# Attention block order paired by query block, with table-driven scheduling of query loads, output projection, accumulation and gating

A Trainium2 kernel in Tile, reviewed for correctness before it was run.

## The reference

~~~python
import numpy as np
import jax
import jax.numpy as jnp
def _softmax(x, axis=-1):
    return jax.nn.softmax(x, axis=axis)
def _gelu(x):
    return jax.nn.gelu(x, approximate=True)
def _silu(x):
    return jax.nn.silu(x)
def _sigmoid(x):
    return jax.nn.sigmoid(x)
def _layernorm(x, axis=-1, eps=1e-05):
    m = jnp.mean(x, axis=axis, keepdims=True)
    v = jnp.var(x, axis=axis, keepdims=True)
    return (x - m) / jnp.sqrt(v + eps)
def _scatter_add(tgt, idx, src, axis=0):
    return tgt.at[idx].add(src)
def _segment_sum(src, seg, n):
    return jax.ops.segment_sum(src, seg, n)
kernel_name = 'mk_recurrent_d1_jaxref_r8_622ddb'
def setup_inputs(seed: int=0):
    np.random.seed(seed)
    _w = jnp.asarray
    def _L0_attn_setup():
        import jax, jax.numpy as jnp
        import numpy as np
        import math
        B, S, DM = (1, 256, 512)
        H, HKV, HD = (32, 8, 128)
        EPS = 1e-06
        NEG_INF = -1e+30
        def _alibi_slopes(n_heads: int) -> np.ndarray:
            start = 2 ** (-2 ** (-(math.log2(n_heads) - 3)))
            return np.array([start * start ** i for i in range(n_heads)], dtype=np.float32)
        def _rmsnorm(t, w):
            tf = t.astype(jnp.float32)
            inv = jax.lax.rsqrt(jnp.mean(tf * tf, axis=-1, keepdims=True) + EPS)
            return (tf * inv * w).astype(t.dtype)
        key = jax.random.key(seed)
        ks = jax.random.split(key, 5)
        std = 0.02
        return {'x': jax.random.normal(ks[0], (B, S, DM), dtype=jnp.float32), 'Wq': jax.random.normal(ks[1], (H * HD, DM), dtype=jnp.float32) * std, 'Wk': jax.random.normal(ks[2], (HKV * HD, DM), dtype=jnp.float32) * std, 'Wv': jax.random.normal(ks[3], (HKV * HD, DM), dtype=jnp.float32) * std, 'Wo': jax.random.normal(ks[4], (H * HD, DM), dtype=jnp.float32).T * (std / math.sqrt(2 * 32)), 'q_norm_w': jnp.ones((HD,), dtype=jnp.float32), 'k_norm_w': jnp.ones((HD,), dtype=jnp.float32)}
    _L0_attn_in = _L0_attn_setup()
    def _L0_ffn_setup():
        import jax, jax.numpy as jnp
        import numpy as np
        GROUP_SIZE = 128
        def dequantize(imatrix, scales, zeros, group_size, out_dtype):
            rs = jnp.repeat(scales, group_size, axis=0)
            rz = jnp.repeat(zeros, group_size, axis=0)
            return ((imatrix.astype(rs.dtype) - rz.astype(rs.dtype)) * rs).astype(out_dtype)
        key = jax.random.key(seed)
        ks = jax.random.split(key, 10)
        H, I, G = (512, 1792, GROUP_SIZE)
        B, S = (4, 256)
        x = jax.random.normal(ks[0], (B, S, H), dtype=jnp.float32)
        gate_w = jax.random.randint(ks[1], (H, I), 0, 16, dtype=jnp.int32)
        gate_z = jax.random.randint(ks[2], (H // G, I), 0, 16, dtype=jnp.int32)
        gate_s = jax.random.uniform(ks[3], (H // G, I), dtype=jnp.float32) * 0.01
        up_w = jax.random.randint(ks[4], (H, I), 0, 16, dtype=jnp.int32)
        up_z = jax.random.randint(ks[5], (H // G, I), 0, 16, dtype=jnp.int32)
        up_s = jax.random.uniform(ks[6], (H // G, I), dtype=jnp.float32) * 0.01
        down_w = jax.random.randint(ks[7], (I, H), 0, 16, dtype=jnp.int32)
        down_z = jax.random.randint(ks[8], (I // G, H), 0, 16, dtype=jnp.int32)
        down_s = jax.random.uniform(ks[9], (I // G, H), dtype=jnp.float32) * 0.01
        return {'x': x, 'gate_w': gate_w, 'gate_z': gate_z, 'gate_s': gate_s, 'up_w': up_w, 'up_z': up_z, 'up_s': up_s, 'down_w': down_w, 'down_z': down_z, 'down_s': down_s}
    _L0_ffn_in = _L0_ffn_setup()
    _d = {'L0_attn_x': _L0_attn_in['x'], 'L0_attn_Wq': _L0_attn_in['Wq'], 'L0_attn_Wk': _L0_attn_in['Wk'], 'L0_attn_Wv': _L0_attn_in['Wv'], 'L0_attn_Wo': _L0_attn_in['Wo'], 'L0_attn_q_norm_w': _L0_attn_in['q_norm_w'], 'L0_attn_k_norm_w': _L0_attn_in['k_norm_w'], 'L0_ffn_gate_w': _L0_ffn_in['gate_w'], 'L0_ffn_gate_z': _L0_ffn_in['gate_z'], 'L0_ffn_gate_s': _L0_ffn_in['gate_s'], 'L0_ffn_up_w': _L0_ffn_in['up_w'], 'L0_ffn_up_z': _L0_ffn_in['up_z'], 'L0_ffn_up_s': _L0_ffn_in['up_s'], 'L0_ffn_down_w': _L0_ffn_in['down_w'], 'L0_ffn_down_z': _L0_ffn_in['down_z'], 'L0_ffn_down_s': _L0_ffn_in['down_s']}
    _x0 = _d['L0_attn_x']
    _d['L0_attn_x'] = jax.random.normal(jax.random.fold_in(jax.random.key(seed), 1), (1, 1024, 512), dtype=_x0.dtype)
    del _x0
    return _d
def reference(L0_attn_x, L0_attn_Wq, L0_attn_Wk, L0_attn_Wv, L0_attn_Wo, L0_attn_q_norm_w, L0_attn_k_norm_w, L0_ffn_gate_w, L0_ffn_gate_z, L0_ffn_gate_s, L0_ffn_up_w, L0_ffn_up_z, L0_ffn_up_s, L0_ffn_down_w, L0_ffn_down_z, L0_ffn_down_s):
    def _L0_attn_ref(x, Wq, Wk, Wv, Wo, q_norm_w, k_norm_w):
        import jax, jax.numpy as jnp
        import numpy as np
        import math
        B, S, DM = (1, 256, 512)
        H, HKV, HD = (32, 8, 128)
        EPS = 1e-06
        NEG_INF = -1e+30
        def _alibi_slopes(n_heads: int) -> np.ndarray:
            start = 2 ** (-2 ** (-(math.log2(n_heads) - 3)))
            return np.array([start * start ** i for i in range(n_heads)], dtype=np.float32)
        def _rmsnorm(t, w):
            tf = t.astype(jnp.float32)
            inv = jax.lax.rsqrt(jnp.mean(tf * tf, axis=-1, keepdims=True) + EPS)
            return (tf * inv * w).astype(t.dtype)
        b, s, _ = x.shape
        G = H // HKV
        q = (x @ Wq.T).reshape(b, s, H, HD).transpose(0, 2, 1, 3)
        k = (x @ Wk.T).reshape(b, s, HKV, HD).transpose(0, 2, 1, 3)
        v = (x @ Wv.T).reshape(b, s, HKV, HD).transpose(0, 2, 1, 3)
        q = _rmsnorm(q, q_norm_w)
        k = _rmsnorm(k, k_norm_w)
        qg = q.reshape(b, HKV, G, s, HD)
        scores = jnp.einsum('bkgqd,bksd->bkgqs', qg, k) / math.sqrt(HD)
        slopes = jnp.asarray(_alibi_slopes(H)).reshape(HKV, G)
        pos = jnp.arange(s, dtype=jnp.float32)
        rel = pos[None, :] - pos[:, None]
        bias = jnp.where(rel > 0, NEG_INF, slopes[:, :, None, None] * rel)
        attn = jax.nn.softmax(scores + bias[None], axis=-1)
        out = jnp.einsum('bkgqs,bksd->bkgqd', attn, v)
        out = out.reshape(b, H, s, HD).transpose(0, 2, 1, 3).reshape(b, s, H * HD)
        return out @ Wo.T
    def _L0_ffn_ref(x, gate_w, gate_z, gate_s, up_w, up_z, up_s, down_w, down_z, down_s):
        import jax, jax.numpy as jnp
        import numpy as np
        GROUP_SIZE = 128
        def dequantize(imatrix, scales, zeros, group_size, out_dtype):
            rs = jnp.repeat(scales, group_size, axis=0)
            rz = jnp.repeat(zeros, group_size, axis=0)
            return ((imatrix.astype(rs.dtype) - rz.astype(rs.dtype)) * rs).astype(out_dtype)
        dt = x.dtype
        gate_proj = dequantize(gate_w, gate_s, gate_z, GROUP_SIZE, dt)
        up_proj = dequantize(up_w, up_s, up_z, GROUP_SIZE, dt)
        down_proj = dequantize(down_w, down_s, down_z, GROUP_SIZE, dt)
        gate = jax.nn.silu(jnp.dot(x, gate_proj))
        up = jnp.dot(x, up_proj)
        return jnp.dot(gate * up, down_proj)
    x = L0_attn_x
    xn = _layernorm(x, axis=-1)
    s = _L0_attn_ref(xn, L0_attn_Wq, L0_attn_Wk, L0_attn_Wv, L0_attn_Wo, L0_attn_q_norm_w, L0_attn_k_norm_w)
    g = _silu(_L0_ffn_ref(xn, L0_ffn_gate_w, L0_ffn_gate_z, L0_ffn_gate_s, L0_ffn_up_w, L0_ffn_up_z, L0_ffn_up_s, L0_ffn_down_w, L0_ffn_down_z, L0_ffn_down_s))
    x = x + s * g
    return x
_drawn_inputs = setup_inputs
def setup_inputs(seed=0):
    import zlib
    import numpy as np
    out = dict(_drawn_inputs(seed))
    spreads = {'L0_attn_q_norm_w': (1.0, 0.6), 'L0_attn_k_norm_w': (1.0, 0.6)}
    factors = {'L0_attn_Wq': 8.0,
     'L0_attn_Wk': 8.0,
     'L0_attn_Wv': 5.924,
     'L0_attn_Wo': 5.873,
     'L0_ffn_gate_s': 8.0,
     'L0_ffn_up_s': 8.0,
     'L0_ffn_down_s': 8.0}
    for name, (base, spread) in spreads.items():
        noise = np.random.default_rng([zlib.crc32(name.encode()), seed]).standard_normal(out[name].shape)
        drawn = base * np.exp(spread * noise) if base else spread * noise
        out[name] = jnp.asarray(drawn.astype(out[name].dtype))
    for name, factor in factors.items():
        out[name] = (out[name] * factor).astype(out[name].dtype)
    return out
~~~

## The kernel before

This version passed the check below.

Parts that the change does not touch are left out, as marked.

~~~python
import math
from contextlib import ExitStack
import numpy as np
import concourse.bass as bass
import concourse.tile as tile
from concourse import mybir
from concourse.masks import make_identity
from concourse._compat import with_exitstack
F32 = mybir.dt.float32
F32R = mybir.dt.float32r
F16 = mybir.dt.float16
BF16 = mybir.dt.bfloat16
I32 = mybir.dt.int32
AF = mybir.ActivationFunctionType
ALU = mybir.AluOpType
AX = mybir.AxisListType
PSUM = bass.MemoryType.PSUM
DRAM = bass.MemoryType.DRAM
P = 128
S = 1024
DM = 512
H = 32
HKV = 8
NH = 4
HD = 128
FF = 1792
NI = FF // P
NT = S // P
HT = NT // 2
KT = DM // P
WARM = 40
QB = 256
NQT = QB // P
MAGIC = 0x5F3759DF
Q_SCALE = 2.0**11
P_SCALE = 2.0**14
V_SCALE = 2.0**14
X_SCALE = 2.0**4
W_SCALE = 2.0**14
FIRST_ORDER = (3, 2, 1, 0)
ORDER = (2, 3, 0, 1)
LAST_ORDER = (2, 3, 1, 0)
AV_LAG = 9
FINISH_BLOCK = 3
KEYS_BLOCK = 2
VALUES_BLOCK = 3
WO_SPLIT = 6
WO_SCALE = 8
WO_LOAD = 10
GATE_LOADS = [25, 26, 28, 30]
GATE_SUMS = [27, 28, 30, 31]
GATE_STEP = 2
PF_BUFS = 5
P16_BUFS = 5
_START = 2 ** (-(2 ** (-(math.log2(H) - 3))))
SLOPES = np.array([_START * _START**i for i in range(H)], dtype=np.float32)
STEEPER = [float(SLOPES[i]) / float(SLOPES[NH - 1]) for i in range(NH)]
@with_exitstack
def attention_gated_by_ffn_kernel(ctx, tc, x, gu_w, gu_z, gu_s, dn_w, dn_z, dn_s, wq, wkv, wo, qnw, knw, out):
    nc = tc.nc
    ve, se, ge, te, sp = nc.vector, nc.scalar, nc.gpsimd, nc.tensor, nc.sync
    const = ctx.enter_context(tc.tile_pool(name="const", bufs=1))
    dram = ctx.enter_context(tc.tile_pool(name="scratch", bufs=1, space=DRAM))
    psum = []
    def ps2(name):
        return psum[0].tile([P, 2, 512], F32, tag="s", name=name)
    def ps1(tag, name):
        return psum[0].tile([P, 512], F32, tag=tag, name=name)
    def rsqrt_seed(v, y):
        ve.tensor_scalar(y.bitcast(I32), v.bitcast(I32), 1, None, ALU.logical_shift_right)
        ve.tensor_scalar(y.bitcast(I32), y.bitcast(I32), -1, MAGIC, ALU.mult, ALU.add)
    def rsqrt(pool, v, y, name, meanwhile):
        t = pool.tile([P, v.shape[1]], F32, name=f"{name}_t")
# ... lines 74 to 77 left out
        ve.tensor_tensor(t, t, y, ALU.mult)
        ve.scalar_tensor_tensor(y, t, 1.5, y, ALU.add, ALU.mult)
    def split_r(src, hi, lo, meanwhile=lambda: None):
        se.copy(hi, src)
        meanwhile()
        ve.tensor_tensor(lo, src, hi.bitcast(F32) if hi.dtype == F32R else hi, ALU.subtract)
    def mm3(ps, lhs, rhs, first, last):
        (lh, ll), (rh, rl) = lhs, rhs
        te.matmul(ps, lhsT=lh, rhs=rh, start=first, stop=False)
        te.matmul(ps, lhsT=lh, rhs=rl, start=False, stop=False)
        te.matmul(ps, lhsT=ll, rhs=rh, start=False, stop=last)
    ident = const.tile([P, P], F32, name="ident")
    make_identity(nc, ident)
    ones_bf = const.tile([P, P], BF16, name="ones_bf")
    ve.memset(ones_bf, 1.0)
    rv = const.tile([P, HKV], F32, name="rv")
    swo = const.tile([P, HKV], F32, name="swo")
    swo16 = const.tile([P, HKV], BF16, name="swo16")
    sg = const.tile([P, HKV], F32, name="sg")
    isg = const.tile([P, HKV], F32, name="isg")
    rvs = const.tile([P, HKV], F32, name="rvs")
    wn = const.tile([P, HD], F32, name="wn")
    cs = const.tile([P, NH], F32, name="cs")
    rc = const.tile([P, 1], F32, name="rc")
    eps = const.tile([P, 3 * HKV // 2, NH], F32, name="eps")
    steep = const.tile([P, NH], F32, name="steep")
    for i in range(NH):
        ve.memset(steep[:, i : i + 1], (STEEPER[i] / Q_SCALE) ** 2)
    gsT = const.tile([P, NI, 2, KT], F32, name="gsT")
    kd = [dram.tile([P, 2, NT, 2 * HD], F16, name=f"kd{i}") for i in range(HKV // 2)]
    vd = [dram.tile([P, NT, 2 * HD], F16, name=f"vd{g}") for g in range(HKV)]
    qd = [dram.tile([NT, P, 2 * NH * HD], F16, name=f"qd{g}") for g in range(HKV)]
    ald = [dram.tile([1, 2 * HD], F32, name=f"ald{i}") for i in range(HKV // 2)]
    gd = dram.tile([NT, P, DM], F32, name="gd")
    left = ExitStack()
    xp = left.enter_context(tc.tile_pool(name="xnT", bufs=1))
    xth = xp.tile([P, KT, S], F16, name="xth")
    xtl = xp.tile([P, KT, S], F16, name="xtl")
    wp = left.enter_context(tc.tile_pool(name="w", bufs=1))
    wide = ctx.enter_context(tc.tile_pool(name="wide", bufs=2, side="right"))
    ffn = ExitStack()
    fp = ffn.enter_context(tc.tile_pool(name="ffn", bufs=1, side="right"))
    h = fp.tile([P, NI, S], F32, name="h")
    gp = ffn.enter_context(tc.tile_pool(name="gu", bufs=2, side="right"))
    fpsum = ffn.enter_context(tc.tile_pool(name="ffn_psum", bufs=4, space=PSUM))
    def pair(name):
        return fpsum.tile([P, 2, 512], F32, tag="pair", name=name)
    gu_raw, gu_int = {}, {}
    z16 = gp.tile([NI, KT * 256], F16, name="z16", bufs=1)
    pick = gp.tile([NI, NI, P], F16, name="pick", bufs=1)
    def gu_zeros():
        zt = gp.tile([NI, KT, 256], I32, tag="wi", name="zt", bufs=3)
# ... lines 130 to 132 left out
    def gu_load(it):
        wi = gp.tile([P, KT, 256], I32, tag="wi", name=f"gui{it}", bufs=3)
# ... lines 135 to 140 left out
    def gu_spread(it):
        ps = pair(f"z_ps{it}")
        for k in range(2):
            te.matmul(ps[:, k, :], lhsT=pick[:, it, :], rhs=z16[:, k * 512 : k * 512 + 512], start=True, stop=True)
        gu_raw[it, "z"] = ps.rearrange("p a c -> p (a c)").rearrange("p (k c) -> p k c", k=KT)
    def gu_subtract(it, m=None):
        if it not in gu_int:
            gu_int[it] = gp.tile([P, KT, 256], F16, tag="wq", name=f"guq{it}", bufs=3)
        c = slice(0, 256) if m is None else slice(m * P, m * P + P)
        ve.tensor_tensor(gu_int[it][:, :, c], gu_raw[it][:, :, c], gu_raw[it, "z"][:, :, c], ALU.subtract)
    gu_sums, behind = {}, ([], [])
    def gu_scaled(unit, m, j, ps):
        it, tb = unit
        w = ps.shape[1]
        if j == 0:
            if tb is None or m == 0:
                tag = m if tb is None else (it + tb + 1) % 2
                two = gu_sums[unit, "tile"] = gp.tile([P, 2, S], F32, tag=("gs", "us")[tag], name=f"g{m}_{it}_{tb}")
            else:
# ... lines 160 to 164 left out
        if j % 2 == 0:
            se.activation(a, ps, AF.Copy, scale=scale)
        else:
            ve.scalar_tensor_tensor(a, ps, scale, a, ALU.mult, ALU.add)
    def gu_first(m, banks):
        two = gp.tile([P, 2, S], F32, tag=("gs", "us")[m], name=f"g{m}_first")
        parts = [two[:, 0, :512], two[:, 1, :512], two[:, 0, 512:]]
        for j, a in enumerate(parts):
            se.activation(a, banks[j], AF.Copy, scale=gsT[:, 0, m, j : j + 1])
        gu_sums[(0, 0), m, 0] = parts[0]
        def rest():
            a, b, c = parts
            ve.scalar_tensor_tensor(c, banks[3], gsT[:, 0, m, 3:4], c, ALU.mult, ALU.add)
            ge.tensor_tensor(a, a, b, ALU.add)
            ge.tensor_tensor(a, a, c, ALU.add)
        return rest
    def gu_total(unit, m):
        a = gu_sums[unit, m, 0]
        ge.tensor_tensor(a, a, gu_sums.pop((unit, m, 2)), ALU.add)
    def gu_gate(unit):
        a = gu_sums[unit, 0, 0]
        se.activation(a, a, AF.Silu)
    def gu_h(unit):
        it, tb = unit
        cols = slice(0, S) if tb is None else slice(tb * 512, tb * 512 + 512)
        engine = ge if tb is None and it % 2 else ve
        engine.tensor_tensor(h[:, it, cols], gu_sums.pop((unit, 0, 0)), gu_sums.pop((unit, 1, 0)), ALU.mult)
    def gu_finish(k):
        if behind[k]:
            (gu_gate, gu_h)[k](behind[k].pop(0))
    def gu_unit(it, tb, subtract=None, first=False, halfway=lambda: None, finish=True, meanwhile=lambda: None, total=True):
        unit = (it, tb)
        w = gu_int[it]
        rest = []
        if subtract is not None and tb is not None:
            gu_spread(subtract)
        for m in range(2):
            ws = slice(m * P, m * P + P)
            banks = {}
            for j in range(KT):
                if tb is None:
                    banks[j] = pair(f"gu_ps{it}_{m}_{j}")
                    for x in (xth, xtl):
                        for k in range(2):
                            te.matmul(
                                banks[j][:, k, :], lhsT=w[:, j, ws], rhs=x[:, j, k * 512 : k * 512 + 512], start=x is xth, stop=x is xtl
                            )
                    banks[j] = banks[j].rearrange("p a c -> p (a c)")
                else:
                    if j % 2 == 0:
                        both = pair(f"gu_ps{it}_{tb}_{m}_{j}")
                    banks[j] = both[:, j % 2, :]
                    if not (first and m == 0):
                        for x in (xth, xtl):
                            te.matmul(
                                banks[j], lhsT=w[:, j, ws], rhs=x[:, j, tb * 512 : tb * 512 + 512], start=x is xth, stop=x is xtl
                            )
                    elif j == KT - 1:
                        for c in (0, 256):
                            for x in (xth, xtl):
                                for i in range(KT):
                                    te.matmul(
                                        banks[i][:, c : c + 256], lhsT=w[:, i, ws], rhs=x[:, i, c : c + 256], start=x is xth, stop=x is xtl
                                    )
                if tb is None:
                    gu_scaled(unit, m, j, banks[j])
                elif j % 2 and not first:
                    for i in (j - 1, j):
                        gu_scaled(unit, m, i, banks[i])
# ... lines 234 to 256 left out
    mv = [const.tile([P, HT, 2], F32, name=f"mv{i}") for i in range(2)]
    rstd, xs, xn, xt_ps, st = {}, {}, {}, {}, {}
    def ln_load(t):
        if t < HT:
            xs[t] = gp.tile([P, DM], F32, tag="dsi" if t % 2 else "dzi", name=f"xs{t}")
# ... lines 262 to 265 left out
    def ln_stats(t):
        st[t] = const.tile([P, 6], F32, tag="st", name=f"st{t}", bufs=3)
# ... lines 268 to 270 left out
    def ln_rstd(half, meanwhile=lambda: None):
        var = const.tile([P, HT], F32, name=f"var{half}")
        ve.tensor_scalar(var, mv[half][:, :, 1], 1e-5, 1.0 / X_SCALE**2, ALU.add, ALU.mult)
        rstd[half] = const.tile([P, HT], F32, name=f"rstd{half}")
        rsqrt(const, var, rstd[half], f"ln{half}", meanwhile)
    def ln_norm(t):
        half, r = divmod(t, HT)
        xn[t] = gp.tile([P, DM], F32, tag="hl" if t % 2 else "hh", name=f"xn{t}", bufs=3)
        if t in (HT, HT + 1):
            if t == HT:
                shift = const.tile([P, HT], F32, name="shift")
# ... lines 282 to 345 left out
    def dn_load(it):
        if it % 2 == 0:
            wi = gp.tile([P, 2, DM], I32, tag="wi", name=f"dni{it}", bufs=3)
            sp.dma_start(wi, dn_w[it * P : (it + 2) * P, :].rearrange("(t p) c -> p t c", p=P))
            dn_raw["pair"] = (wi, wi.bitcast(F32))
        zi = gp.tile([P, DM], I32, tag="dzi", name=f"dnz{it}")
        si = gp.tile([P, DM], F32, tag="dsi", name=f"dns{it}")
        sp.dma_start(zi, dn_z[it].partition_broadcast(P))
        sp.dma_start(si, dn_s[it].partition_broadcast(P))
        dn_raw[it] = tuple(w[:, it % 2, :] for w in dn_raw["pair"]) + (zi, si)
    def dn_dequant(it, engine=ge):
        wi, wf, zi, si = dn_raw[it]
        ve.tensor_tensor(wf, wi, zi, ALU.subtract)
        engine.tensor_tensor(wf, wf, si, ALU.mult)
    def dn_split_w(it):
        if it % 2 == 0:
            wh = gp.tile([P, 2, DM], F32R, tag="wq", name=f"dnh{it}", bufs=3)
            wl = gp.tile([P, 2, DM], F32R, tag="dwl", name=f"dnl{it}")
# ... lines 364 to 366 left out
    def dn_split_h(it, tb):
        hh = gp.tile([P, 512], F32R, tag="hh", name=f"hh{it}_{tb}", bufs=3)
        hl = gp.tile([P, 512], F32R, tag="hl", name=f"hl{it}_{tb}", bufs=3)
# ... lines 370 to 372 left out
    def wo_squares_load(g):
        wo_raw[g] = gp.tile([P, NH, DM], F32, tag=("gs", "us")[g % 2], name=f"wo_sq{g}")
# ... lines 375 to 378 left out
    qwb = wp.tile([P, HD], F32, name="qwb")
    kwb = wp.tile([P, HD], F32, name="kwb")
    wm = wp.tile([P, 1], F32, name="wm")
# ... lines 382 to 393 left out
    def finish_step():
        for f in finishing.pop(clock[0], ()):
            f()
        clock[0] += 1
    def defer(steps, f):
        finishing.setdefault(clock[0] + steps, []).append(f)
    def spare(k, name):
        return ps2(name)[:, 0, :] if k else pair(name)[:, 0, :]
    class Projection:
# ... lines 403 to 407 left out
        def load(self, j):
            if j == 0:
                self.raw = wide.tile([P, KT, 512], F32, tag="wide", name=f"w{self.name}")
            sp.dma_start(self.raw[:, j], (wq if self.kind == "q" else wkv)[self.i, :, j])
        def squares(self):
            self.sa = wp.tile([P, NH], F32, tag="sa", name=f"sa_{self.name}")
            self.sb = wp.tile([P, NH], BF16, tag="sb", name=f"sb_{self.name}")
            self.sq = wp.tile([P, KT, 256], BF16, tag="sq", name=f"sq_{self.name}")
# ... lines 416 to 422 left out
        def norms(self):
# ... lines 424 to 429 left out
            self.am = wp.tile([P, NH], F32, tag="am", name=f"am_{self.name}", bufs=2)[:, :n]
# ... lines 431 to 436 left out
            if self.kind == "kv":
                self.al = wp.tile([P, 256], F32, tag="al", name=f"al{self.i}")
# ... lines 439 to 445 left out
        def factors(self):
            if self.kind == "kv":
                self.ri = wp.tile([P, 2], F32, tag="ri", name=f"ri{self.i}")
# ... lines 449 to 453 left out
        def split_head(self, i):
            if i == 0:
                self.wh = wp.tile([P, KT, 512], F16, tag="wh", name=f"wh_{self.name}", bufs=2)
                self.wl = wp.tile([P, KT, 512], F16, tag="wl", name=f"wl_{self.name}", bufs=2)
# ... lines 458 to 465 left out
        def tile(self, t):
            n, half, r = self.n, t // HT, t % HT
            if r == 0:
                self.f[half] = fq.tile([P, HT, n, HD], F32, tag="f", name=f"f_{self.name}_{half}", bufs=3)
                self.ss[half] = fq.tile([P, HT, n], F32, tag="ss", name=f"ss_{self.name}_{half}", bufs=3)
                self.jk = wp.tile([P, NH, HD], BF16, tag="jk", name=f"jk_{self.name}_{half}")
# ... lines 472 to 476 left out
            for i in range(n):
                se.activation(
                    self.jk[:, i],
                    ps[:, i * HD : (i + 1) * HD],
                    AF.Square,
                    scale=STEEPER[i] / Q_SCALE if self.kind == "q" else 1.0,
                    accum_out=self.ss[half][:, r, i : i + 1],
                )
            if self.kind == "kv":
                if t == 0:
                    self.v16 = vp16.tile([P, 2, NT, 2, HD], F16, tag="v16", name=f"v16_{self.i}")
                v16 = self.v16[:, :, t]
                vp = ps[:, 256:512].rearrange("p (g d) -> p g d", g=2)
                se.copy(v16[:, :, 0, :], vp)
                ve.tensor_tensor(v16[:, :, 1, :], vp, v16[:, :, 0, :], ALU.subtract)
# ... lines 492 to 496 left out
        def inverse(self, half):
            m = HT * self.n
            a = fq.tile([P, m], F32, tag="ms", name=f"ms_{self.name}_{half}")
            y = fq.tile([P, m], F32, tag="inv", name=f"inv_{self.name}_{half}")
            w = fq.tile([P, m], F32, tag="nwt", name=f"nwt_{self.name}_{half}")
            ve.scalar_tensor_tensor(
# ... lines 503 to 506 left out
                ALU.mult,
                ALU.add,
            )
            self.inv[half] = (y, a, w)
            if self.by_root:
                se.activation(y, a, AF.Sqrt)
            else:
                rsqrt_seed(a, y)
        def newton(self, half, first):
            y, a, w = self.inv[half]
            if first and self.by_root:
                ve.reciprocal(y, y)
            ge.tensor_tensor(w, a, y, ALU.mult)
            ge.tensor_tensor(w, w, y, ALU.mult)
            ge.tensor_scalar(w, w, -0.5, 1.5, ALU.mult, ALU.add)
            ge.tensor_tensor(y, y, w, ALU.mult)
        def normalize(self, t):
            half, r, n = t // HT, t % HT, self.n
            f = self.f[half][:, r]
            ib = self.inv[half][0][:, n * r : n * r + n].unsqueeze(2).to_broadcast([P, n, HD])
            ge.tensor_tensor(f, f, ib, ALU.mult)
        def halves(self, t):
            f = self.f[t // HT][:, t % HT]
            n = self.n
            if self.kind == "q":
                a16 = fq.tile([P, 2, n, HD], F16, tag="a16", name=f"q16_{self.i}_{t}", bufs=5)
                hi, lo = a16[:, 0], a16[:, 1]
            else:
                a16 = fq.tile([P, 2, 2, HD], F16, tag="a16", name=f"k16_{self.i}_{t}", bufs=5)
# ... lines 536 to 538 left out
            ve.tensor_tensor(lo, f, hi, ALU.subtract)
            defer(2 if self.k == len(projections) - 1 else 1, lambda: self.transposed(t, a16))
        def transposed(self, t, a16):
            tr = fq.tile([P, 2 * self.n, P], F16, tag="tr", name=f"tr_{self.name}_{t}", bufs=5)
            sp.dma_start_transpose(tr, a16.rearrange("p a g d -> p (a g d)"))
            defer(4 if self.k == len(projections) - 1 else 2, lambda: self.store(t, tr))
        def store(self, t, tr):
            if self.kind == "q":
# ... lines 547 to 549 left out
    projections = []
    for pr in range(HKV // 2):
        for kind, i in (("kv", pr), ("q", 2 * pr), ("q", 2 * pr + 1)):
            projections.append(Projection(len(projections), kind, i))
    def prepare(k, t):
        if k < len(projections):
            p = projections[k]
            if t == -1:
                p.squares()
            elif t == 1:
                p.norms()
            elif t == 2:
                p.scale()
            elif t == 6:
                p.factors()
            if 2 <= t < 2 + p.n:
                p.split_head(t - 2)
            elif p.kind == "kv" and 4 <= t < 6:
                p.split_values(t - 4)
    def down_begin():
# ... lines 570 to 572 left out
    for it in range(3, NI):
# ... lines 574 to 576 left out
        gu_unit(
            it,
            None,
            it + 1 if not last else None,
            meanwhile={NI - 2: lambda: dn_dequant(0, ve), NI - 1: down_begin}.get(it, lambda: None),
            total=not last,
        )
        if it == NI - 5:
# ... lines 585 to 594 left out
    for it in range(NI):
        for tb in range(2):
# ... lines 597 to 608 left out
            wh, wl = dn_w_hl[it]
            hh, hl = dn_h_hl.pop((it, tb))
            for i in range(4):
                c = slice(i * P, i * P + P)
                mm3(acc[tb][i], (hh[:, c], hl[:, c]), (wh, wl), it == 0, it == NI - 1)
            if tb:
                if 0 <= it - 3 < HKV:
                    wo_squares_load(it - 3)
                if 0 <= it - 5 < HKV:
                    wo_squares(it - 5)
                if it in (1, 2):
                    gu_total((NI - 1, None), it - 1)
                elif it == 3:
                    gu_finish(0)
                elif it == 4:
                    gu_finish(1)
                elif it == 5:
                    norm_weights()
                elif NI - 6 <= it < NI - 1:
                    prepare(0, 8 - NI + it)
                if it == NI - 2:
# ... lines 630 to 636 left out
    psum.append(ctx.enter_context(tc.tile_pool(name="psum", bufs=2, space=PSUM)))
    vp16 = left.enter_context(tc.tile_pool(name="values", bufs=1))
    fq = ctx.enter_context(tc.tile_pool(name="finish", bufs=2, side="right"))
    ap1 = ctx.enter_context(tc.tile_pool(name="attn1", bufs=2, side="right"))
    def queue_half(p, half):
        last = p is projections[-1]
        def due(steps, i, f):
            t = half * HT + i
            c = TILES - early + BS * (NB * (1 + t // 2) + FINISH_BLOCK) + 4 * (t % 2) if last else clock[0] + i
            finishing.setdefault(c + steps, []).append(f)
        due(0, 0, lambda: p.inverse(half))
        if p.by_root:
            due(1, 0, lambda: p.newton(half, True))
        else:
            for i in range(3):
                due((i + 1) // 2, 0, lambda i=i: p.newton(half, i == 0))
        for i in range(HT):
            t = half * HT + i
            due(4, i, lambda t=t: p.halves(t))
            due(2, i, lambda t=t: p.normalize(t))
    NB = S // QB
    blocks = [(g, qb) for g in range(HKV) for qb in (FIRST_ORDER if g == 0 else ORDER if g < HKV - 1 else LAST_ORDER)]
    units = [(g, qb, hh) for g, qb in blocks for hh in range(NH)]
    kT, vT, qT, woh, wol = {}, {}, {}, {}, {}
    trel, pT, oT, wor = {}, {}, {}, {}
    def load_keys(g):
        kT[g] = ap1.tile([P, NT, 2, P], F16, tag="kT", name=f"kT{g}")
        sp.dma_start(kT[g].rearrange("p t a k -> p t (a k)"), kd[g // 2][:, g % 2])
    def load_values(g):
        vT[g] = ap1.tile([P, NT, 2, HD], F16, tag="vT", name=f"vT{g}")
        sp.dma_start(vT[g].rearrange("p t a d -> p t (a d)"), vd[g])
    def load_queries(g, qb):
        qT[g, qb] = ap1.tile([P, NQT, 2, NH, P], F16, tag="qT", name=f"qT{g}_{qb}")
        sp.dma_start(
            qT[g, qb].rearrange("p t a g q -> p t (a g q)"), qd[g][qb * NQT : (qb + 1) * NQT].rearrange("t p c -> p t c")
        )
    def wo_factors(k):
        if k == 0:
            ve.tensor_tensor(rvs, rv, rv, ALU.mult)
            ve.tensor_tensor(swo16, rvs, swo, ALU.mult)
        elif k == 1:
            wo_ps.append(ps2("wo_ps")[:, 0, :HKV])
            te.matmul(wo_ps[0], lhsT=ones_bf, rhs=swo16, start=True, stop=True)
        else:
            ve.tensor_scalar(sg, wo_ps.pop(), 1.0 / W_SCALE**2, 1e-30, ALU.mult, ALU.max)
            rsqrt_seed(sg, sg)
            ve.reciprocal(isg, sg)
            ve.tensor_tensor(rvs, rv, sg, ALU.mult)
    def load_wo(g, i):
        wor[g, i] = late[0].tile([P, DM], F32, tag="wor", name=f"wor{g}_{i}", bufs=4)
        sp.dma_start(wor[g, i], wo[(g * NH + i) * HD : (g * NH + i + 1) * HD, :])
    def scale_wo(g, i):
        ge.tensor_scalar(wor[g, i], wor[g, i], rvs[:, g : g + 1], None, ALU.mult)
    def split_wo(g, i):
        woh[g, i] = late[0].tile([P, DM], F16, tag="woh", name=f"woh{g}_{i}", bufs=5)
        wol[g, i] = late[0].tile([P, DM], F16, tag="wol", name=f"wol{g}_{i}", bufs=5)
        raw = wor.pop((g, i))
        se.copy(woh[g, i], raw)
        ge.tensor_tensor(wol[g, i], raw, woh[g, i], ALU.subtract)
    def relative(g):
        rel = trel[g] = ap1.tile([P, S], F32, tag="trel", name=f"trel{g}")
        if g == 0:
            ge.iota(rel, pattern=[[-1, S]], base=S - P, channel_multiplier=1, allow_small_or_imprecise_dtypes=True)
            ge.affine_select(rel, rel, pattern=[[-1, S]], compare_op=ALU.is_ge, fill=1e20, base=S - P, channel_multiplier=1)
            ge.tensor_scalar(rel, rel, rc, float(SLOPES[NH - 1]), ALU.mult, ALU.mult)
        else:
            ge.tensor_scalar(rel, trel[g - 1], float(SLOPES[g * NH + NH - 1] / SLOPES[g * NH - 1]), None, ALU.mult)
    s_ps, pf, rows16, p16, av_ps, op_ps = {}, {}, {}, {}, {}, {}
    def scores(u, qt):
        g, qb, hh = units[u]
        w = (NQT * qb + qt + 1) * P
        ps = ps2(f"s{u}_{qt}").rearrange("p a c -> p (a c)")
        q = qT[g, qb][:, qt]
        for c0 in range(0, w, 512):
            c1 = min(w, c0 + 512)
            kt = kT[g][:, c0 // P : c1 // P]
            mm3(ps[:, c0:c1], (q[:, 0, hh, :], q[:, 1, hh, :]), (kt[:, :, 0, :], kt[:, :, 1, :]), True, True)
        s_ps[u, qt] = ps[:, :w]
    def exponentials(u, qt):
        ps = s_ps.pop((u, qt))
        w = ps.shape[1]
        if qt == 0:
            rows16[u] = [ap1.tile([P, NQT], F32, tag=f"row{k}", name=f"row{k}_{u}", bufs=4) for k in range(4)]
        least, total, inverse, scale = rows16[u]
        p = ap1.tile([P, S], F32, tag="pf", name=f"pf{u}_{qt}", bufs=PF_BUFS)[:, :w]
        c = slice(qt, qt + 1)
        g, qb, hh = units[u]
        ve.tensor_tensor_reduce(p, ps, trel[g][:, S - w :], cs[:, hh : hh + 1], 3e38, ALU.add, ALU.min, least[:, c])
        se.activation(p, p, AF.Exp, bias=least[:, c], scale=-1.0, accum_out=total[:, c])
        pf[u, qt] = p.rearrange("p (t k) -> p t k", k=P)
    def split_hi(u, qt):
        least, total, inverse, scale = rows16[u]
        if qt == 0:
            ve.reciprocal(inverse, total)
            se.activation(scale, inverse, AF.Copy, scale=P_SCALE)
        nk = pf[u, qt].shape[1]
        p16[u, qt] = ap1.tile([P, NT, 2, P], F16, tag="p16", name=f"p16_{u}_{qt}", bufs=P16_BUFS)[:, :nk]
        se.activation(p16[u, qt][:, :, 0, :], pf[u, qt], AF.Copy, scale=scale[:, qt : qt + 1])
    def split_lo(u, qt):
        p, h16 = pf.pop((u, qt)), p16.pop((u, qt))
        nk = p.shape[1]
        if qt == 0:
            pool, tag = (wide, "wide") if u % 4 < 2 else (late[0], "pT")
            pT[u] = pool.tile([P, NT, 2, QB], F16, tag=tag, name=f"pT{u}", bufs=2)
        hi, lo, scale = h16[:, :, 0, :], h16[:, :, 1, :], rows16[u][3][:, qt : qt + 1]
        ve.scalar_tensor_tensor(lo, p, scale, hi, ALU.mult, ALU.subtract)
        sp.dma_start_transpose(
            pT[u][:, :nk, :, qt * P : qt * P + P].rearrange("p t a q -> p (t a) q"), h16.rearrange("p t a k -> p (t a k)")
        )
    def values(u, part, between):
        g, qb, hh = units[u]
        nk = NQT * (qb + 1)
        if part == 0:
            av_ps[u] = ps1("o", f"av{u}")[:, :QB]
        ps = av_ps[u]
        per = nk // NQT
        for kt in range(part * per, part * per + per):
            if kt % per == per - 1:
                between()
            c0 = max(0, kt - NQT * qb) * P
            mm3(
                ps[:, c0:],
                (vT[g][:, kt, 0, :], vT[g][:, kt, 1, :]),
                (pT[u][:, kt, 0, c0:], pT[u][:, kt, 1, c0:]),
                kt == 0,
                kt == nk - 1,
            )
    def heads_hi(u):
        oh = late[0].tile([P, QB], F16, tag="oh", name=f"oh{u}", bufs=8)
        ol = late[0].tile([P, QB], F16, tag="ol", name=f"ol{u}", bufs=8)
        se.activation(oh, av_ps[u], AF.Copy, scale=1.0 / P_SCALE)
        oT[u] = (oh, ol)
    def heads_lo(u):
        oh, ol = oT[u]
        ve.scalar_tensor_tensor(ol, av_ps.pop(u), 1.0 / P_SCALE, oh, ALU.mult, ALU.subtract)
    nb = len(units) // NH
    def out_proj(b, i, part):
        if part == 0:
            op_ps[b, i] = last_ps[i] if b == nb - 1 else ps1("m", f"op{b}_{i}")
        oh, ol = oT[b * NH + part]
        g = blocks[b][0]
        cols = slice(i * P, i * P + P)
        mm3(op_ps[b, i], (oh[:, cols], ol[:, cols]), (woh[g, part], wol[g, part]), part == 0, part == NH - 1)
    gates = {}
    def gate_load(b):
        g, qb = blocks[b]
        gx = fq.tile([P, 2, NQT, DM], F32, tag="f", name=f"gx{qb}", bufs=3)
        t0 = qb * NQT
        sp.dma_start(gx[:, 0], gd[t0 : t0 + NQT].rearrange("t p c -> p t c"))
        sp.dma_start(gx[:, 1], x[t0 * P : (t0 + NQT) * P, :].rearrange("(t p) c -> p t c", p=P))
        gates[b] = gx
    def gate_partial(b, i):
        g, qb = blocks[b]
        gx, yt = gates[b], y_[0][:, qb * NQT + i, :]
        ge.tensor_tensor(yt, yt, gx[:, 0, i], ALU.mult)
        ge.tensor_tensor(yt, yt, gx[:, 1, i], ALU.add)
    def accumulate(b, i):
        g, qb = blocks[b]
        ps = op_ps.pop((b, i))
        t = qb * NQT + i
        yt = y_[0][:, t, :]
        undo = isg[:, g : g + 1]
        if g == 0:
            ve.tensor_scalar(yt, ps, undo, None, ALU.mult)
        elif g < HKV - 1:
            ve.scalar_tensor_tensor(yt, ps, undo, yt, ALU.mult, ALU.add)
        else:
            gt = gates[b][:, 0, i]
            ve.scalar_tensor_tensor(gt, ps, undo, gt, ALU.mult, ALU.mult)
            (ge if (b, i) == (nb - 2, NQT - 1) else ve).tensor_tensor(gt, gt, yt, ALU.add)
            sp.dma_start(out[t * P : (t + 1) * P, :], gt)
    order = [(u, qt) for u in range(len(units)) for qt in range(NQT)]
    nn, BS = len(order), NH * NQT
    late, y_ = [], []
    TILES = NT * len(projections)
    def at(n):
        return order[n] if 0 <= n < nn else None
    def step(n):
        nonlocal last_ps
        if n < nn:
            u, qt = order[n]
            g, qb, hh = units[u]
            b = u // NH
            if qt == 0 and hh == 1 and b + 1 < nb:
                load_queries(*blocks[b + 1])
            if qt == 0 and hh == 3 and g + 1 < HKV:
                if b % NB == KEYS_BLOCK:
                    relative(g + 1)
                    load_keys(g + 1)
                elif b % NB == VALUES_BLOCK:
                    load_values(g + 1)
            scores(u, qt)
        done = at(n - AV_LAG - 1)
        done = done[0] if done and done[1] == NQT - 1 else None
        if done is not None:
            heads_hi(done)
        for stage, lag in ((exponentials, 1), (split_hi, NQT + 1), (split_lo, NQT + 2)):
            if at(n - lag):
                stage(*at(n - lag))
        if done is not None:
            heads_lo(done)
        b, r = divmod(n - AV_LAG - BS - 2, BS)
        if 0 <= b < nb - 1 and r % NH == NH - 1 and n < nn + AV_LAG + 1:
            accumulate(b, r // NH)
        finish_step()
        m = n - AV_LAG - BS - 1
        def project():
            b, r = divmod(m, BS)
            if 0 <= b < nb - 1:
                out_proj(b, *divmod(r, NH))
        if at(n - AV_LAG):
            values(*at(n - AV_LAG), project)
        else:
            project()
        if done is not None and done // NH == nb - 1:
            if done % NH == 0:
                last_ps = [ps2(f"op_last{i}")[:, 0, :] for i in range(NQT)]
            for i in range(NQT):
                out_proj(nb - 1, i, done % NH)
            if done % NH == NH - 1:
                accumulate(nb - 2, NQT - 1)
                for i in range(NQT):
                    accumulate(nb - 1, i)
        b, r = divmod(n - AV_LAG, BS)
        if r == 2 and b in GATE_LOADS:
            gate_load(nb - NB + GATE_LOADS.index(b))
        if b in GATE_SUMS and 0 <= r - GATE_STEP < NQT:
            gate_partial(nb - NB + GATE_SUMS.index(b), r - GATE_STEP)
        for lead, act in ((WO_SPLIT, split_wo), (WO_SCALE, scale_wo), (WO_LOAD, load_wo)):
            w, r = divmod(m + lead, NB * BS)
            if 0 <= w < HKV and r in range(0, 2 * NH, 2):
                act(w, r // 2)
    last_ps, wo_ps = None, []
    relative(0)
    last_kv = len(projections) - 3
    WO_FACTORS = [(last_kv, 5), (last_kv, 7), (last_kv + 1, 0)]
    early = 0
    for k, p in enumerate(projections):
        if k == len(projections) - 3:
            load_keys(0)
            load_values(0)
            load_queries(*blocks[0])
        for t in range(NT):
            prepare(k + 1, t)
            if t == NT - 2:
                prepare(k + 2, -1)
            if k + 2 < len(projections) and t < KT:
                projections[k + 2].load(t)
            if t == HT:
                p.undo()
            if (k, t) in WO_FACTORS:
                wo_factors(WO_FACTORS.index((k, t)))
            p.tile(t)
            finish_step()
            if t % HT == HT - 1:
                queue_half(p, t // HT)
            if k >= len(projections) - 2 and t % 2 == 0:
                step(early)
                early += 1
    left.close()
    late.append(ctx.enter_context(tc.tile_pool(name="attn2", bufs=2)))
    y_.append(late[0].tile([P, NT, DM], F32, name="y", bufs=1))
    for n in range(early, nn + AV_LAG + 1):
        step(n)
def kernel(**inputs):
    import concourse.bacc as bacc
    from concourse.bass_utils import run_bass_kernel_spmd
    a = {n: np.asarray(v) for n, v in inputs.items()}
    gu = np.stack([a["L0_ffn_gate_w"].reshape(KT, P, NI, P), a["L0_ffn_up_w"].reshape(KT, P, NI, P)], axis=3)
    gs = np.stack([a["L0_ffn_gate_s"].reshape(KT, NI, P), a["L0_ffn_up_s"].reshape(KT, NI, P)], axis=2)
    wq = a["L0_attn_Wq"].T.reshape(KT, P, HKV, NH * HD)
    wk = a["L0_attn_Wk"].T.reshape(KT, P, HKV // 2, 2 * HD)
    wv = a["L0_attn_Wv"].T.reshape(KT, P, HKV // 2, 2 * HD)
    laid = {
        "x": a["L0_attn_x"].reshape(S, DM),
# ... lines 912 to 922 left out
    }
    nc = bacc.Bacc("TRN2", target_bir_lowering=False, num_devices=1)
    arrays, args = {}, []
    for name, v in laid.items():
        v = np.ascontiguousarray(v)
        arrays[f"in_{name}"] = v
        args.append(nc.dram_tensor(f"in_{name}", v.shape, mybir.dt.from_np(v.dtype), kind="ExternalInput").ap())
    args.append(nc.dram_tensor("out_y", (S, DM), F32, kind="ExternalOutput").ap())
    ET = mybir.EngineType
# ... lines 932 to 936 left out
~~~

## The change

The attention phase now processes two query blocks of a group together. It alternates a long and a short causal block head by head, so that work per step is more even. Output projection, accumulation and query loads are placed by tables (`op_at`, `acc_at`, `q_at`) built once; the first two were placed by `divmod` arithmetic on the step number before. The last group keeps single blocks, and its projections run two per step near the end. `qT` and the head tiles get more buffers to cover the longer lifetimes.

~~~diff
--- before.py
+++ after.py
@@ -36,23 +36,23 @@
 P_SCALE = 2.0**14
 V_SCALE = 2.0**14
 X_SCALE = 2.0**4
 W_SCALE = 2.0**14
-FIRST_ORDER = (3, 2, 1, 0)
-ORDER = (2, 3, 0, 1)
-LAST_ORDER = (2, 3, 1, 0)
+FIRST_ORDER = ((3, 0), (2, 1))
+ORDER = ((2, 1), (3, 0))
+LAST_ORDER = ((2,), (3,), (1,), (0,))
 AV_LAG = 9
+KEYS_STEP = 22
+VALUES_STEP = 30
 FINISH_BLOCK = 3
-KEYS_BLOCK = 2
-VALUES_BLOCK = 3
 WO_SPLIT = 6
 WO_SCALE = 8
 WO_LOAD = 10
-GATE_LOADS = [25, 26, 28, 30]
-GATE_SUMS = [27, 28, 30, 31]
-GATE_STEP = 2
+GATE_LOADS = [211, 219, 235, 251]
+GATE_SUMS = [227, 243, 251, 259]
 PF_BUFS = 5
 P16_BUFS = 5
+OH_BUFS = 12
 _START = 2 ** (-(2 ** (-(math.log2(H) - 3))))
 SLOPES = np.array([_START * _START**i for i in range(H)], dtype=np.float32)
 STEEPER = [float(SLOPES[i]) / float(SLOPES[NH - 1]) for i in range(NH)]
 @with_exitstack
@@ -654,10 +654,10 @@
             t = half * HT + i
             due(4, i, lambda t=t: p.halves(t))
             due(2, i, lambda t=t: p.normalize(t))
     NB = S // QB
-    blocks = [(g, qb) for g in range(HKV) for qb in (FIRST_ORDER if g == 0 else ORDER if g < HKV - 1 else LAST_ORDER)]
-    units = [(g, qb, hh) for g, qb in blocks for hh in range(NH)]
+    blocks = [(g, qbs) for g in range(HKV) for qbs in (FIRST_ORDER if g == 0 else ORDER if g < HKV - 1 else LAST_ORDER)]
+    units = [(g, qb, hh) for g, qbs in blocks for hh in range(NH) for qb in qbs]
     kT, vT, qT, woh, wol = {}, {}, {}, {}, {}
     trel, pT, oT, wor = {}, {}, {}, {}
     def load_keys(g):
         kT[g] = ap1.tile([P, NT, 2, P], F16, tag="kT", name=f"kT{g}")
@@ -665,9 +665,9 @@
     def load_values(g):
         vT[g] = ap1.tile([P, NT, 2, HD], F16, tag="vT", name=f"vT{g}")
         sp.dma_start(vT[g].rearrange("p t a d -> p t (a d)"), vd[g])
     def load_queries(g, qb):
-        qT[g, qb] = ap1.tile([P, NQT, 2, NH, P], F16, tag="qT", name=f"qT{g}_{qb}")
+        qT[g, qb] = ap1.tile([P, NQT, 2, NH, P], F16, tag="qT", name=f"qT{g}_{qb}", bufs=4)
         sp.dma_start(
             qT[g, qb].rearrange("p t a g q -> p t (a g q)"), qd[g][qb * NQT : (qb + 1) * NQT].rearrange("t p c -> p t c")
         )
     def wo_factors(k):
@@ -761,53 +761,69 @@
                 kt == 0,
                 kt == nk - 1,
             )
     def heads_hi(u):
-        oh = late[0].tile([P, QB], F16, tag="oh", name=f"oh{u}", bufs=8)
-        ol = late[0].tile([P, QB], F16, tag="ol", name=f"ol{u}", bufs=8)
+        oh = late[0].tile([P, QB], F16, tag="oh", name=f"oh{u}", bufs=OH_BUFS)
+        ol = late[0].tile([P, QB], F16, tag="ol", name=f"ol{u}", bufs=OH_BUFS)
         se.activation(oh, av_ps[u], AF.Copy, scale=1.0 / P_SCALE)
-        oT[u] = (oh, ol)
+        oT[units[u]] = (oh, ol)
     def heads_lo(u):
-        oh, ol = oT[u]
+        oh, ol = oT[units[u]]
         ve.scalar_tensor_tensor(ol, av_ps.pop(u), 1.0 / P_SCALE, oh, ALU.mult, ALU.subtract)
-    nb = len(units) // NH
-    def out_proj(b, i, part):
+    final = blocks[-1][0], blocks[-1][1][0]
+    def out_proj(g, qb, i, part):
         if part == 0:
-            op_ps[b, i] = last_ps[i] if b == nb - 1 else ps1("m", f"op{b}_{i}")
-        oh, ol = oT[b * NH + part]
-        g = blocks[b][0]
+            op_ps[g, qb, i] = last_ps[i] if (g, qb) == final else ps1("m", f"op{g}_{qb}_{i}")
+        oh, ol = oT[g, qb, part]
         cols = slice(i * P, i * P + P)
-        mm3(op_ps[b, i], (oh[:, cols], ol[:, cols]), (woh[g, part], wol[g, part]), part == 0, part == NH - 1)
+        mm3(op_ps[g, qb, i], (oh[:, cols], ol[:, cols]), (woh[g, part], wol[g, part]), part == 0, part == NH - 1)
     gates = {}
-    def gate_load(b):
-        g, qb = blocks[b]
+    def gate_load(qb):
         gx = fq.tile([P, 2, NQT, DM], F32, tag="f", name=f"gx{qb}", bufs=3)
         t0 = qb * NQT
         sp.dma_start(gx[:, 0], gd[t0 : t0 + NQT].rearrange("t p c -> p t c"))
         sp.dma_start(gx[:, 1], x[t0 * P : (t0 + NQT) * P, :].rearrange("(t p) c -> p t c", p=P))
-        gates[b] = gx
-    def gate_partial(b, i):
-        g, qb = blocks[b]
-        gx, yt = gates[b], y_[0][:, qb * NQT + i, :]
+        gates[qb] = gx
+    def gate_partial(qb, i):
+        gx, yt = gates[qb], y_[0][:, qb * NQT + i, :]
         ge.tensor_tensor(yt, yt, gx[:, 0, i], ALU.mult)
         ge.tensor_tensor(yt, yt, gx[:, 1, i], ALU.add)
-    def accumulate(b, i):
-        g, qb = blocks[b]
-        ps = op_ps.pop((b, i))
+    def accumulate(g, qb, i, other=False):
+        ps = op_ps.pop((g, qb, i))
         t = qb * NQT + i
         yt = y_[0][:, t, :]
         undo = isg[:, g : g + 1]
         if g == 0:
             ve.tensor_scalar(yt, ps, undo, None, ALU.mult)
         elif g < HKV - 1:
             ve.scalar_tensor_tensor(yt, ps, undo, yt, ALU.mult, ALU.add)
         else:
-            gt = gates[b][:, 0, i]
+            gt = gates[qb][:, 0, i]
             ve.scalar_tensor_tensor(gt, ps, undo, gt, ALU.mult, ALU.mult)
-            (ge if (b, i) == (nb - 2, NQT - 1) else ve).tensor_tensor(gt, gt, yt, ALU.add)
+            (ge if other else ve).tensor_tensor(gt, gt, yt, ALU.add)
             sp.dma_start(out[t * P : (t + 1) * P, :], gt)
     order = [(u, qt) for u in range(len(units)) for qt in range(NQT)]
     nn, BS = len(order), NH * NQT
+    op_at, acc_at, q_at, op_first = {}, {}, {}, {}
+    begin, free = 0, 0
+    for k, (g, qbs) in enumerate(blocks[:-1]):
+        steps = BS * len(qbs)
+        for qb, lead in zip(blocks[k + 1][1], (6, 10) if steps > BS else (2,)):
+            q_at.setdefault(begin + lead, []).append((blocks[k + 1][0], qb))
+        begin += steps
+        due = begin + AV_LAG + 1
+        n, taken = max(free, due), 0
+        op_first.setdefault(g, n)
+        for qb in qbs:
+            for i in range(NQT):
+                for part in range(NH):
+                    op_at.setdefault(n, []).append((g, qb, i, part))
+                    if part == NH - 1:
+                        acc_at.setdefault(n + 1, []).append((g, qb, i))
+                    taken += 1
+                    if taken == 2 or n < due + NH or k < len(blocks) - 3:
+                        n, taken = n + 1, 0
+        free = n + (taken > 0)
     late, y_ = [], []
     TILES = NT * len(projections)
     def at(n):
         return order[n] if 0 <= n < nn else None
@@ -815,16 +831,15 @@
         nonlocal last_ps
         if n < nn:
             u, qt = order[n]
             g, qb, hh = units[u]
-            b = u // NH
-            if qt == 0 and hh == 1 and b + 1 < nb:
-                load_queries(*blocks[b + 1])
-            if qt == 0 and hh == 3 and g + 1 < HKV:
-                if b % NB == KEYS_BLOCK:
+            for due in q_at.get(n, ()):
+                load_queries(*due)
+            if g + 1 < HKV:
+                if n % (NB * BS) == KEYS_STEP:
                     relative(g + 1)
                     load_keys(g + 1)
-                elif b % NB == VALUES_BLOCK:
+                elif n % (NB * BS) == VALUES_STEP:
                     load_values(g + 1)
             scores(u, qt)
         done = at(n - AV_LAG - 1)
         done = done[0] if done and done[1] == NQT - 1 else None
@@ -834,39 +849,39 @@
             if at(n - lag):
                 stage(*at(n - lag))
         if done is not None:
             heads_lo(done)
-        b, r = divmod(n - AV_LAG - BS - 2, BS)
-        if 0 <= b < nb - 1 and r % NH == NH - 1 and n < nn + AV_LAG + 1:
-            accumulate(b, r // NH)
+        if n < nn + AV_LAG + 1:
+            for due in acc_at.get(n, ()):
+                accumulate(*due)
         finish_step()
-        m = n - AV_LAG - BS - 1
         def project():
-            b, r = divmod(m, BS)
-            if 0 <= b < nb - 1:
-                out_proj(b, *divmod(r, NH))
+            for due in op_at.get(n, ()):
+                out_proj(*due)
         if at(n - AV_LAG):
             values(*at(n - AV_LAG), project)
         else:
             project()
-        if done is not None and done // NH == nb - 1:
-            if done % NH == 0:
+        if done is not None and units[done][:2] == final:
+            g, qb, hh = units[done]
+            if hh == 0:
                 last_ps = [ps2(f"op_last{i}")[:, 0, :] for i in range(NQT)]
             for i in range(NQT):
-                out_proj(nb - 1, i, done % NH)
-            if done % NH == NH - 1:
-                accumulate(nb - 2, NQT - 1)
+                out_proj(g, qb, i, hh)
+            if hh == NH - 1:
+                for due in acc_at.get(nn + AV_LAG + 1, ()):
+                    accumulate(*due, other=True)
                 for i in range(NQT):
-                    accumulate(nb - 1, i)
-        b, r = divmod(n - AV_LAG, BS)
-        if r == 2 and b in GATE_LOADS:
-            gate_load(nb - NB + GATE_LOADS.index(b))
-        if b in GATE_SUMS and 0 <= r - GATE_STEP < NQT:
-            gate_partial(nb - NB + GATE_SUMS.index(b), r - GATE_STEP)
+                    accumulate(g, qb, i)
+        if n in GATE_LOADS:
+            gate_load(LAST_ORDER[GATE_LOADS.index(n)][0])
+        for i in range(NQT):
+            if n - i in GATE_SUMS:
+                gate_partial(LAST_ORDER[GATE_SUMS.index(n - i)][0], i)
         for lead, act in ((WO_SPLIT, split_wo), (WO_SCALE, scale_wo), (WO_LOAD, load_wo)):
-            w, r = divmod(m + lead, NB * BS)
-            if 0 <= w < HKV and r in range(0, 2 * NH, 2):
-                act(w, r // 2)
+            for g, first in op_first.items():
+                if n + lead - first in range(0, 2 * NH, 2):
+                    act(g, (n + lead - first) // 2)
     last_ps, wo_ps = None, []
     relative(0)
     last_kv = len(projections) - 3
     WO_FACTORS = [(last_kv, 5), (last_kv, 7), (last_kv + 1, 0)]
@@ -874,9 +889,10 @@
     for k, p in enumerate(projections):
         if k == len(projections) - 3:
             load_keys(0)
             load_values(0)
-            load_queries(*blocks[0])
+            for qb in blocks[0][1]:
+                load_queries(0, qb)
         for t in range(NT):
             prepare(k + 1, t)
             if t == NT - 2:
                 prepare(k + 2, -1)
~~~

## The check

The check is the build for the chip, then a run in the instruction-level simulator with its race detector on. The run must end, and the outputs must be finite and agree with the reference within bounds. The ways it can end:

A. it passes
B. a data race: two accesses to the same memory (SBUF, PSUM or DRAM) that nothing orders, a PSUM bank conflict among them
C. a semaphore race: a wait that different increments can meet, or an increment or clear that is not ordered with a wait and can change what the wait sees
D. deadlock or hang: instructions wait on each other for ever, whether the build finds the cycle, the simulator stops, or the run times out
E. NaN or inf turns up in an output or on the way
F. wrong values: finite, but they differ from the reference by more than the check allows
G. a read of memory that was never written or still holds another tile's data, or an access out of bounds
H. the build refuses the kernel: no space, an operand or instruction that the hardware rules do not allow, or a check of the builder such as low-precision accumulation
I. the chip stops the program with an error

## The review, before the run

**Tables.** `blocks` has 14 pairs and 4 singles. That still gives 128 units and 256 steps, 32 per group.
- For k = 0..13, `due` is 16(k+1)+10 and the 16 projections fill `due`..`due`+15, so for k = 0..12 `free` equals the next `due`.
- For k = 14 they run at 250..257. With two per step, k = 15 takes 258..261 and k = 16 takes 262..265.
- The loop ends at 265. `acc_at[266]` holds only `(7, 1, 1)`, and the final branch drains it through `acc_at.get(nn + AV_LAG + 1, ())`. Nothing is dropped or run twice.

**Heads before projection.** For every block but the final one, the last `heads_hi` is at its end + 9, and its first `out_proj` is at end + 10 or later. `oT` is keyed by `units[u]`, matching `oT[g, qb, part]`.

**`oh`/`ol`, 12 slots.** Unit u is written at step 2u+11. In a pair starting at B, the first query block's heads are freed at B+30..33 and the second's at B+38..41. At most 10 are alive, and the single-block tail also peaks at 10. Even strict rotation would only wait one step (a write at B+37 for a read at B+38), with no cycle.

**`qT`, 4 slots.** Loads come at begin+6 and begin+10, when only the current pair is still needed. The first pair is loaded explicitly. The tail loads at 214, 226, 234 and 242 precede their blocks. The last `qd[7]` store is near step 158.

**Keys, values, bias.** Steps 22 and 30 modulo 32 equal the old positions. `kT`, `vT` and `trel` of group g-1 are finished by then.

**`wor`/`woh`/`wol`.** `op_first[g]` is 32g+26, including 250 for g = 7. The fifth `woh` slot takes the next group's first weight. The second is split at 32g+54, after `project()` in that step has read the old part 0. The first load is at step 16, after `late` exists; the early steps are 0..7.

**PSUM.** The Trainium skill's PSUM page gives 8 banks of 2 KiB. Tags `s`, `o` and `m` use 4+2+2, as before. Each `m` tile is accumulated at most one step after its last projection, before the tile two later starts. `last_ps` is allocated at 259, after the last scores (255) and exponentials (256).

**`pT`, `pf`, `p16`, `row`.** These depend only on step lag and are unchanged. `values` still calls `between` exactly once per part, including qb = 0 where `per` is 1.

**Gating.** Group 6 accumulates y for qb 2 by 226, qb 1 by 234, qb 3 by 242 and qb 0 by 250. `GATE_SUMS` at 227, 251, 243 and 259 each follow. Group 7 accumulates later still.

**Least trusted: `gx` slots.** Tag `f` has three slots and four gate loads. `gx0` is loaded at 251 and needs the slot of `gx2`. `accumulate(7, 2, i)` now runs at 254 and 258, where it used to be 246 and 250. In code order the load therefore precedes the last uses of the tile it replaces. With strict order per engine this would hang, since the `out` DMA of `gx2` sits behind the load on `sp`. Tile assigns the slot at first write and lets other ready work pass. Nothing that `gx2`'s release needs depends on `gx0`, and `gx0` is the last tile of its tag. The load is only delayed.

**SBUF space.** `qT` adds 8 KiB and the heads add 4 KiB. In the attention phase:
- right side: `wide` 16,384 + `finish` about 45,632 + `attn1` about 82,432
- left side: `attn2` 63,488 + constants about 2,600

The total is about 210,500 bytes. The Trainium skill's SBUF page gives about 208 KiB usable. It fits with roughly 2.4 KB spare, assuming small padding and no large constant in the omitted lines. Before `left` closes, the sum is about 195 KB.

**Numerics.** Each y element still sums groups, heads and key tiles in the same order, with the same scales.

**Names.** `nb`, `KEYS_BLOCK`, `VALUES_BLOCK` and `GATE_STEP` have no remaining visible use. The new outer `due` does not clash with the local one in `queue_half`.

Chances: A 0.82, B 0.01, C 0.01, D 0.06, E 0.01, F 0.02, G 0.01, H 0.05, I 0.01.

Forecast: A

## The result

The version deadlocked.

~~~text
DeadlockException: Deadlock detected!
Tile gx0_12736 (needed by I-12737, InstDMACopy from kernel.py::783) is waiting for a slot of tag 'f' of pool 'finish' (bufs=3); all of that tag's slots are held by gx1_12200, gx2_11426, gx3_11697.
Tile p16_126_1_12854 (needed by I-12855, InstActivation from kernel.py::734) is waiting for a slot of tag 'p16' of pool 'attn1' (bufs=5); all of that tag's slots are held by p16_124_0_12721, p16_124_1_12748, p16_125_0_12780, p16_125_1_12802, p16_126_0_12836.
If the tiles on a line above must be live at the same time, raise bufs= for their tag or give some of them another tag.
  line 948, in kernel: with tile.TileContext(nc) as tc, tc.manual_schedule(engines={ET.PE, ET.DVE, ET.Activation, ET.Pool, ET.SP}):
~~~

## The repair

A later version passed the same check. Against the failing version:

~~~diff
--- before.py
+++ after.py
@@ -41,20 +41,20 @@
 ORDER = ((2, 1), (3, 0))
 LAST_ORDER = ((2,), (3,), (1,), (0,))
 AV_LAG = 9
 KEYS_STEP = 22
 VALUES_STEP = 30
 FINISH_BLOCK = 3
 WO_SPLIT = 6
 WO_SCALE = 8
 WO_LOAD = 10
-GATE_LOADS = [211, 219, 235, 251]
-GATE_SUMS = [227, 243, 251, 259]
+GATE_LOADS = [211, 219, 235, 259]
+GATE_SUMS = [227, 243, 251, 263]
 PF_BUFS = 5
 P16_BUFS = 5
 OH_BUFS = 12
 _START = 2 ** (-(2 ** (-(math.log2(H) - 3))))
 SLOPES = np.array([_START * _START**i for i in range(H)], dtype=np.float32)
 STEEPER = [float(SLOPES[i]) / float(SLOPES[NH - 1]) for i in range(NH)]
 @with_exitstack
 def attention_gated_by_ffn_kernel(ctx, tc, x, gu_w, gu_z, gu_s, dn_w, dn_z, dn_s, wq, wkv, wo, qnw, knw, out):
     nc = tc.nc
~~~

## Why

**The fault.** `GATE_LOADS = [211, 219, 235, 251]` issues the fourth gate load before the last uses of all three tiles that hold its slots. The slots come from `gx = fq.tile([P, 2, NQT, DM], F32, tag="f", name=f"gx{qb}", bufs=3)`. Indexed by `LAST_ORDER`, the loads are gx2 at step 211, gx3 at 219, gx1 at 235 and gx0 at 251.

Each holder's last use is the output store in `accumulate`, `sp.dma_start(out[t * P : (t + 1) * P, :], gt)`. The new tables place these stores late:
- The pair (6, (3, 0)) has `due` 234, and its 16 projections fill steps 234 to 249, so `free` is 250.
- The single block (7, (2,)), k = 14, has `due` 242, but `n, taken = max(free, due), 0` starts it at 250. As 14 is below `len(blocks) - 3` = 15, it runs one projection per step, 250 to 257. Its accumulations fall at 254 and 258.
- gx3 is accumulated at 260 and 262. gx1 is accumulated at 264 and after the last projection of the tail.

Before the change, group 7's first block accumulated at 246 and 250. A load at 251 then came one step after gx2's last store.

**Code order on `sp`.** The waiter, gx0's load, stands at step 251. The holders' stores stand at 254 and 258 (gx2), 260 and 262 (gx3), and later (gx1). All are on the same queue. The tool text shows `tc.manual_schedule(engines={ET.PE, ET.DVE, ET.Activation, ET.Pool, ET.SP})`; that this keeps SP in code order is inferred from the name and from the deadlock. The load waits for a slot, and each store that would free one waits behind the load.

**The second line is a consequence.** `split_lo` issues each `p16` transpose on `sp`. The first one behind the load is for (124, 0), order index 248, at step 252. Five tiles, 124_0 to 126_0, fill `P16_BUFS`, so `split_hi(126, 1)` at step 256 finds no slot. Raising `P16_BUFS` would not break the cycle on `sp`.

**The repair.** Moving the last entry of `GATE_LOADS` from 251 to 259 breaks the cycle. `accumulate(7, 2, 1)` and its store are issued at step 258, so gx0's load now stands behind everything that releases gx2. The waiter no longer precedes the stores of gx2, and one free slot is enough; it still precedes those of gx3 and gx1.

The change of the last `GATE_SUMS` entry from 259 to 263 is not needed to break this cycle. Within a step `gate_load` is called before `gate_partial`, so 259 for both would still be in a valid code order. It would make Pool wait on a load just issued. Steps 263 and 264 still precede the final accumulation at 265. No run separates the two edits.

**Not settled.** Whether 258 would do (its accumulation precedes the gate load in the step) is not run. A fourth `f` slot, which the tool suggests, is not run either. It would cost 8 KiB per partition, against a spare of about 2.4 KB by the review's estimate.

## On a chip

The build stops, so no program reaches a chip. If the same queue order and slot waits were emitted as semaphore waits, SP would wait for stores queued behind its own load and the kernel would hang; this rests on the code, and on the Trainium skill's page on debugging hangs, which lists unsatisfiable waits as a cause.

## The review in hindsight

The review named the cause and chose another letter. It picked the `gx` slots as least trusted, computed 254 and 258 against 251, and wrote "With strict order per engine this would hang, since the `out` DMA of `gx2` sits behind the load on `sp`." That is the cycle the tool reports.

The step that went wrong is "Tile assigns the slot at first write and lets other ready work pass." Reordering that may happen was taken as reordering that will rescue the order written. "Nothing that `gx2`'s release needs depends on `gx0`" holds for data, but not for the queue the two share. "The load is only delayed" followed from that.

The `tc.manual_schedule` call appears only in the tool text, so missing it is no fault. The printed code still gave warning. The old accumulations at 246 and 250 with the load at 251 put the load exactly one step after the release, and the gate loads and sums are placed by hand-chosen step constants. The change moved the release by eight steps and left 251 alone. A safety argument that fails under strict order, with no line showing that SP may reorder, deserved far more than 0.06 for D.

The message contradicts none of the rest of the table arithmetic, though it tests little of it.

## What to carry to other kernels

When a change moves the last use of a pooled tile, recompute the step of every later load that takes its slot, including constants the change leaves alone. If the load and the releasing store are issued on one queue that keeps code order, the store must come first in code order. Do not close such a cycle by assuming the scheduler will let ready work pass; find the line that allows it, or treat each engine as in order.
